# A change to a kernel

A Trainium2 kernel in raw Bass. Each change is traced through the code before it is run; then its result is given, and at the end why.

## The inputs

From the reference program:

~~~python
kernel_name = 'mk_flamingo_gated_d1_seqx_r8_ae8b08'
~~~

The reference program's inputs, by name, type and shape:

~~~text
x: float32 [128, 64, 128]
ctx_1024: float32 [128, 64, 128]
mask_BxS2_ik0: int32 [128, 64]
g_xattn: float32 [1]
g_ffn: float32 [1]
L0_xattn_WQ: float32 [128, 128]
L0_xattn_WK: float32 [128, 128]
L0_xattn_WV: float32 [128, 128]
L0_xattn_WO: float32 [128, 128]
L0_ffn_gate_w: float32 [8, 128]
L0_ffn_gate_b: float32 [8]
L0_ffn_w1: float32 [8, 128, 128]
L0_ffn_b1: float32 [8, 128]
L0_ffn_w3: float32 [8, 128, 128]
L0_ffn_b3: float32 [8, 128]
L0_ffn_w2: float32 [8, 128, 128]
L0_ffn_b2: float32 [8, 128]
L0_ffn_ws1: float32 [256, 128]
L0_ffn_bs1: float32 [256]
L0_ffn_ws3: float32 [256, 128]
L0_ffn_bs3: float32 [256]
L0_ffn_ws2: float32 [128, 256]
L0_ffn_bs2: float32 [128]
~~~

## The kernel

This version passes the check below. Parts that the changes do not touch are left out, as marked.

~~~python
import concourse.bass as bass
from concourse import mybir
from contextlib import ExitStack
BATCH, SEQ, DIM, HEADS = 128, 64, 128, 16
DK = DIM // HEADS
EXPERTS, INTER, TOPK, SHARED = 8, 128, 2, 256
TOKENS = BATCH * SEQ
TILE = 128
TILES = TOKENS // TILE
UT = 2
UNITS = TILES // UT
UTOK = UT * TILE
UB = UTOK // SEQ
HALF = SEQ // 2
NEG = -1.0e30
EPS = 1e-5
SCORE_SCALE = float(DK) ** -0.5
HG = 4
# ... lines 19 to 25 stand in the diff
ETILE = 256
REGION = TOKENS + ETILE
SPARE = EXPERTS * REGION
ETILES = (TOPK * TOKENS // ETILE + EXPERTS - 1 + 1) // 2 * 2
# ... lines 30 to 36 stand in the diff
    def __init__(self, k, first, units):
        self.k, self.first, self.units = k, first, units
        self.last = first + units - 1
        self.tiles = UT * units
        self.place = first % RING
        self.slots = slice(self.place * UT, (self.place + units) * UT)
        assert self.place + units <= RING
def all_groups():
    first, found = 0, []
    for k, units in enumerate(GROUP_UNITS):
# ... lines 47 to 50 left out
GROUPS = all_groups()
GROUP_OF = [g for g in GROUPS for _ in range(g.units)]
ENDING = {g.last: g for g in GROUPS}
def rows_sent(u):
    return 16 * TOPK * UT * (u // RING + 1)
def copies_landed(g):
    return 16 * sum(1 for o in GROUPS if o.place == g.place and o.k <= g.k)
def is_unit(n):
    return 0 <= n < UNITS
class Links:
    def __init__(self, engine, sem):
        self.engine, self.sem, self.count = engine, sem, 0
    def done(self, ins):
        ins.then_inc(self.sem, 1)
        self.count += 1
    def wait(self, apart=False):
        if apart:
            wait_apart(self.engine, (self.sem, self.count))
        else:
            self.engine.wait_ge(self.sem, self.count)
def wait_apart(engine, *waits):
    for s, v in waits:
        engine.wait_ge(s, v)
    engine.nop(nofuse=True)
def spread(ap, axis, n):
    wide = ap.unsqueeze(axis)
    shape = list(wide.shape)
    shape[axis] = n
    return wide.broadcast_to(shape)
def build_program(nc, x, inputs_t, mask, attention_w, shared_w, experts, consts, dest_rows, pad_rows, out):
    f32, bf16, i32, u32 = mybir.dt.float32, mybir.dt.bfloat16, mybir.dt.int32, mybir.dt.uint32
    ALU, ACT, AX = mybir.AluOpType, mybir.ActivationFunctionType, mybir.AxisListType
    routed = nc.dram_tensor("routed_rows", [SPARE + SPARES * ETILE, ROW], f32, kind="Internal").ap()
    results = nc.dram_tensor("expert_results", [TOPK * TOKENS + PADS * ETILE, DIM], f32, kind="Internal").ap()
    ctx = ExitStack()
    with ctx:
        def sb(name, shape, dt=f32):
            return ctx.enter_context(nc.sbuf_tensor(name, shape, dt))
        def sem(name):
            return ctx.enter_context(nc.semaphore(name))
        X = sb("X", [128, TILES, DIM])
        X2T = sb("X2T", [128, TOKENS])
        CST = sb("CST", [128, consts.shape[1]])
        DEST = sb("DEST", [128, TOPK, TILES], i32)
        at = {}
        pos = 0
# ... lines 97 to 103 stand in the diff
        ONES = sb("ONES", [128, 128], bf16)
        BASE = sb("BASE", [128, EXPERTS], bf16)
        TG = sb("TG", [128, 2])
        NM, MASKED = sb("NM", [128, TILES]), sb("MASKED", [128, TILES])
        CARRY = sb("CARRY", [128, EXPERTS], bf16)
        AW = sb("AW", [128, attention_w.shape[1]])
        WQ_IN, WK, WV, WO = (AW[:, i * DIM:(i + 1) * DIM] for i in range(4))
        GW, GB = AW[:, 4 * DIM:4 * DIM + EXPERTS], AW[:, 4 * DIM + EXPERTS:4 * DIM + 2 * EXPERTS]
# ... lines 112 to 116 left out
        BS = SW[:, 2 * SHARED + SHARED // 128 * DIM:2 * SHARED + SHARED // 128 * DIM + 4].rearrange("p (w c) -> p w c", w=2)
# ... lines 118 to 121 left out
        BANKS = ctx.enter_context(nc.psum_tensor("BANKS", [128, 8, 512], f32))
        PS = [BANKS[:, i, :] for i in range(8)]
        with ExitStack() as own:
            def sa(name, shape, dt=f32):
                return own.enter_context(nc.sbuf_tensor(name, shape, dt))
# ... lines 127 to 140 left out
            PT = sa("PT", [128, 4, 512])
# ... lines 142 to 154 left out
            PF = sa("PF", [128, GT, TOPK])
            IDX = sa("IDX", [128, TOPK, RING * UT], i32)
            STAGE = sa("STAGE", [128, TOPK, RING * UT, ROW])
# ... lines 158 to 163 stand in the diff
            scattered = [sem(f"scattered{r}") for r in range(RING)]
            stage_in = [sem(f"stage_in{r}") for r in range(RING)]
            (stat1, stat2, rs_done, qk_ready, qk_out, v_ready, v_out, s_ready, filled, sub_done, exp_done, t_ready, pt_out,
             pv_ready, norm_done, turned, at_out, x2t_out, t1_ready, op_done, lg_done, resid, xn2_done, nl_done, e_done, w_done, oh_done,
             carry_done, idx_done, stage_dest, dve_own, pool_own) = (sem(n) for n in (
                 "stat1", "stat2", "rs_done", "qk_ready", "qk_out", "v_ready", "v_out", "s_ready", "filled", "sub_done", "exp_done",
# ... lines 170 to 182 stand in the diff
            HT = sa("HT", [128, 2, 2, ETILE])
            YB = sa("YB", [128, 2, 2, DIM])
            YW = sa("YW", [128, 2, 2, 2, DIM])
            SGS = sa("SGS", [128, 2, UTOK])
            HS = sa("HS", [128, 2, 2, UTOK])
            ZB = sa("ZB", [128, UT, DIM])
            TX, H, SH, ZP, YP = PS[0], PS[1:3], PS[3:5], PS[5], PS[6:8]
            SH_EARLY = (PS[0:2], PS[2:4])
            tiles_in = [sem(f"tiles_in{b}") for b in range(SLOTS)]
            sent = [sem(f"sent{b}") for b in range(SLOTS)]
            (count_ready, counts_known, meta_done, padded, tx_ready, tx_out, h_ready, sg_done, ht_done, y_ready, yb_done, yw_done,
             sh_ready, sgs_done, hs_done, z_ready, zb_done, x_done) = (sem(n) for n in (
                 "count_ready", "counts_known", "meta_done", "padded", "tx_ready", "tx_out", "h_ready", "sg_done", "ht_done", "y_ready",
# ... lines 196 to 209 stand in the diff
                return slice(u * UT, (u + 1) * UT)
            def slots_of(u):
                g = GROUP_OF[u]
                return range((u - g.first) * UT, (u - g.first + 1) * UT)
            def ring_of(u):
# ... lines 215 to 244 stand in the diff
            def _(sp):
                def load_x(u):
                    sp.dma_start(X[:, tiles_of(u), :], x[:, tiles_of(u), :]).then_inc(x_in[u % 2], 16)
                def load_t(u):
                    sp.dma_start(XCT[:, u % 2, :, :], inputs_t[:, u * 2 * UTOK:(u + 1) * 2 * UTOK]).then_inc(t_in[u % 2], 16)
# ... lines 250 to 256 left out
                def step(n):
# ... lines 258 to 261 left out
                    if is_unit(e):
                        sp.wait_ge(qk_out, e + 1)
                        if e >= 2:
                            sp.wait_ge(s_ready, e - 1)
                        for j in range(HG):
                            sp.dma_start(KB[j::HG, e % 2, j, :], QK[j::HG, 2, :]).then_inc(kb_in[e % 2], 16)
# ... lines 268 to 303 stand in the diff
                pe.wait_ge(consts_in, 16)
                pe.wait_ge(weights_in, 16)
                nc.tensor.matmul(M1[:, 0:DIM], CENTRE, WQ_IN, start=True, stop=True).then_inc(wq_raw, 1)
# ... lines 307 to 323 left out
                def turn(u, p, half):
                    for g in (2 * half, 2 * half + 1):
                        for c in range(2):
                            o = 256 * (g % 2) + 128 * c
                            if p is PH:
                                cols = PH[:, u % 2, g, 128 * c:128 * c + 128]
                            else:
                                cols = PL[:, u % 2, g, 2 * c:2 * c + 2, :]
                            last = nc.tensor.transpose(T[half][:, o:o + 128], cols, ident)
                    last.then_inc(t_ready, 1)
                def p_v(u, t):
                    for hp in range(HEADS // 2):
                        for b in range(UB):
                            q = slice(32 * b, 32 * b + 32)
                            o = 128 * (hp % 4) + 32 * b
                            c = (t * (HEADS // 2) + hp) * VW
                            last = nc.tensor.matmul(M0[q, c:c + VW], PT[:, 2 * (1 - t) + hp // 4, o:o + 32],
# ... lines 341 to 347 stand in the diff
                    for t in range(g.tiles - 1):
                        nc.tensor.matmul(RANKS[:, (t + 1) * EXPERTS:c], ONES[:, :], spread(OHS[:, t, :], 1, g.tiles - 1 - t),
                                         start=False, stop=False)
                    return nc.tensor.matmul(RANKS[:, 0:c], ONES[:, :], spread(CARRY[:, :], 1, g.tiles), start=False, stop=True)
# ... lines 352 to 359 left out
                def inner_ahead(unit):
                    pe.wait_ge(sub_done, 2 * UNITS)
                    pe.wait_ge(x2t_out, unit + 1)
                    pe.wait_ge(shared_in, 16)
                    inner(SH_EARLY[unit], unit)
                def step(n):
# ... lines 366 to 373 left out
                    if is_unit(u):
                        pe.wait_ge(exp_done, 2 * u + 1)
                        if u >= 1:
                            pe.wait_ge(pt_out, 4 * u - 1)
# ... lines 378 to 385 stand in the diff
                        pe.wait_ge(norm_done, w + 1)
                        for t in range(UT):
                            last = nc.tensor.transpose(M0[:, t * TILE:(t + 1) * TILE], A[:, t, :], ident)
                    if is_unit(v):
                        pe.wait_ge(xn2_done, v + 1)
# ... lines 391 to 425 left out
                    if is_unit(v):
                        pe.wait_ge(x2t_out, v + 1)
                        for t in range(UT):
                            last = nc.tensor.matmul(LOGITS[:, t * EXPERTS:(t + 1) * EXPERTS],
# ... lines 430 to 439 stand in the diff
                        pe.wait_ge(qk_out, e + 1)
                        for t in range(UT):
                            last = nc.tensor.matmul(M1[:, t * DIM:(t + 1) * DIM], XCT[:, e % 2, 1, t * TILE:(t + 1) * TILE], WV,
# ... lines 443 to 450 stand in the diff
                            last = nc.tensor.matmul(ZP[:, t * DIM:(t + 1) * DIM], HS[:, par, c, t * TILE:(t + 1) * TILE],
                                                    WS2[:, c, :], start=(c == 0), stop=(c == 1))
                    last.then_inc(z_ready, 1)
# ... lines 454 to 504 left out
            def _(act):
# ... lines 506 to 511 left out
                def copy(dst, src):
                    return nc.scalar.activation(dst, src, ACT.Copy)
                def p_out(u, c):
                    act.wait_ge(t_ready, 4 * u + c + 1)
                    if c == 0 and u >= 1:
                        act.wait_ge(pv_ready, u)
                    copy(PT[:, c, :], T[c % 2][:, :]).then_inc(pt_out, 1)
# ... lines 519 to 523 left out
                def step(n):
# ... lines 525 to 548 left out
                    if is_unit(e):
                        act.wait_ge(v_ready, e + 1)
                        for b in range(2):
                            for j in range(2):
                                copy(VX[SEQ * j:SEQ * j + SEQ, e % VBUFS, :, b, :, DK * j:DK * j + DK],
# ... lines 554 to 572 stand in the diff
                        nc.scalar.activation(SGS[:, c, :], banks[0][:, c * UTOK:(c + 1) * UTOK], ACT.Silu,
                                             bias=BS[:, 0, c:c + 1]).then_inc(sgs_done, 1)
                def early_step(m):
                    if m < EARLY:
# ... lines 577 to 582 stand in the diff
                    if is_step(it, j):
                        for p in range(2):
                            act.wait_ge(h_ready, 2 * n + p + 1)
                            nc.scalar.activation(SG[:, p, :], H[p][:, 0:ETILE], ACT.Silu, bias=WB[:, j % SLOTS, p, 384:385]).then_inc(sg_done, 1)
# ... lines 587 to 599 left out
            def _(dve):
# ... lines 601 to 621 left out
                def statistics(u, st, mv, done):
                    for t in range(UT):
                        last = nc.vector.bn_stats(st[:, t, :], X[:, u * UT + t, :])
                    own_v.done(last)
                    own_v.wait(apart=True)
                    for t in range(UT):
                        last = nc.vector.bn_aggr(mv[:, t, :], st[:, t, :])
                    last.then_inc(done, 1)
                def softmax_shift(i):
                    own_v.done(nc.vector.tensor_reduce(out=MX[:, 1], in_=SCORES[:, :, 1], axis=AX.X, op=ALU.max))
                    own_v.wait()
                    nc.vector.tensor_tensor(PH[:, i % 2].rearrange("p g (h k) -> p g h k", h=HG), SCORES[:, :, 1],
                                            spread(MX[:, 1], 3, SEQ), ALU.subtract).then_inc(sub_done, 1)
                    own_v.done(nc.vector.tensor_reduce(out=MX[:, 0], in_=SCORES[:, :, 0, :, HALF:], axis=AX.X, op=ALU.max))
                    own_v.wait()
                    nc.vector.tensor_tensor(PL[:, i % 2, :, :, 0:HALF], SCORES[:, :, 0, :, HALF:],
# ... lines 638 to 655 stand in the diff
                    own_v.wait()
                    nc.vector.tensor_copy(IDX[:, :, g.slots].rearrange("p s t -> p t s"), PF[:, 0:n, :]).then_inc(idx_done, 1)
                    nc.vector.scalar_tensor_tensor(
                        out=STAGE[:, :, g.slots, DIM].rearrange("p s t -> p t s"), in0=EX[:, 0:n, EXPERTS:], scalar=TG[:, 1:2],
                        in1=spread(RZ[:, 0:n], 2, TOPK), op0=ALU.mult, op1=ALU.mult).then_inc(w_done, 1)
                def choose_tiles(v):
                    slots = slots_of(v)
                    dve.wait_ge(lg_done, v + 1)
                    for s in slots:
                        ins = nc.vector.max(LM[:, s, EXPERTS:], LM[:, s, 0:EXPERTS])
                    own_v.done(ins)
                    own_v.wait()
                    for s in slots:
                        ins = nc.vector.max_index(I8[:, s, :], LM[:, s, EXPERTS:], LM[:, s, 0:EXPERTS])
                    own_v.done(ins)
                def choose(g):
                    n = g.tiles
                    nc.vector.tensor_tensor(NL[:, 0:n, :], LM[:, 0:n, 0:EXPERTS + TOPK],
                                            LM[:, 0:n, EXPERTS:EXPERTS + 1].broadcast_to([128, n, EXPERTS + TOPK]), ALU.subtract
                                            ).then_inc(nl_done, 1)
                    own_v.wait()
                    own_v.done(nc.vector.tensor_tensor(OH[:, 0:n], spread(spread(iota8, 1, TOPK), 1, n),
                                                       spread(I8[:, 0:n, 0:TOPK], 3, EXPERTS), ALU.is_equal))
                    own_v.wait()
                    nc.vector.tensor_tensor(OHS[:, 0:n, :], OH[:, 0:n, 0, :], OH[:, 0:n, 1, :], ALU.add).then_inc(oh_done, 1)
# ... lines 681 to 705 stand in the diff
                    if is_unit(i):
                        dve.wait_ge(s_ready, i + 1)
                        softmax_shift(i)
# ... lines 709 to 728 left out
                        choose_tiles(v)
                    if g:
                        place(g)
# ... lines 732 to 750 stand in the diff
                        dve.wait_ge(sgs_done, 2 * m + c + 1)
                        nc.vector.scalar_tensor_tensor(out=HS[:, par, c, :], in0=banks[1][:, c * UTOK:(c + 1) * UTOK], scalar=BS[:, 1, c:c + 1],
                                                       in1=SGS[:, c, :], op0=ALU.add, op1=ALU.mult).then_inc(hs_done, 1)
# ... lines 754 to 794 left out
            def _(pool):
                own_p = Links(pool, pool_own)
                pool.wait_ge(dest_in, 16)
                pool.wait_ge(setup, SETUP)
                queue = []
                def scatter(g, s, t):
# ... lines 801 to 843 stand in the diff
                    b, turn = slot(j - 1)
                    n = SLOTS * it + j - 1
                    for p in range(2):
# ... lines 847 to 854 left out
        with ExitStack() as own:
# ... lines 856 to 888 left out
            def _(act):
                def body(it, b, first):
                    n = it * NB + b
                    act.wait_ge(out_ready, n + 1)
# ... lines 893 to 899 stand in the diff
    tables = {
        "ident": np.eye(128),
# ... lines 902 to 908 stand in the diff
        "base": (p[:, None] == 0) * np.arange(EXPERTS)[None, :] * REGION,
        "centre": np.eye(DIM) - 1.0 / DIM,
    }
    consts = np.concatenate([tables[n].astype(np.float32) for n, _ in CONST_WIDTHS], axis=1)
    dest = np.arange(TOPK)[None, :, None] * TOKENS + p[:, None, None] * TILES + np.arange(TILES)[None, None, :]
    pad = np.zeros((PADS * ETILE, ROW), np.float32)
# ... lines 915 to 924 left out
    consts, dest, pad = shape_constants(np)
# ... lines 926 to 957 left out
    rows = np.asarray(r.results[0]["out"]).reshape(UB, HALF, UNITS, UT, DIM)
    return np.ascontiguousarray(rows.transpose(2, 0, 3, 1, 4)).reshape(BATCH, SEQ, DIM)
~~~

## The check

Each version is built for the chip and then run in the instruction-level simulator with its race detector on. The run must end, and the outputs must be finite and agree with the reference within bounds. A version can fail by a data race, a semaphore race, a deadlock, NaN or inf, wrong values, a read of memory that it has not written, or a refusal by the build. The simulator fills memory that was never written with NaN and refuses most reads of bytes that still belong to an earlier tile.

## Change 1, to the kernel above

~~~diff
--- before.py
+++ after.py
@@ -19,7 +19,8 @@
 VW = 2 * DK + 2
 VBUFS = 4
 SETUP = 4 + 3 * 4 + 7
-GROUP_UNITS = (4,) * 6 + (2, 2, 1, 1, 1, 1)
+GROUP_UNITS = (4,) * 4 + (2,) * 3 + (1,) * 10
+PER_STEP = 5
 GT = UT * max(GROUP_UNITS)
 RING = 12
 ROW = DIM + 2
@@ -30,7 +31,9 @@
 SPARES = ETILES - TOPK * TOKENS // ETILE
 PADS = EXPERTS + SPARES
 WROW = 3 * INTER + 2 + DIM
-EARLY = 6
+EARLY = 5
+UNSHARED = (0, 1, 5, 9, 13, 17, 21, 25, 29)
+AHEAD = 3
 SLOTS = 8
 CG = 4
 class Group:
@@ -97,7 +100,7 @@
         for name, width in CONST_WIDTHS:
             at[name] = CST[:, pos:pos + width]
             pos += width
-        ident, iota8, tri8, iota_tiles, CENTRE = (at[n] for n in ("ident", "iota8", "tri8", "iota_tiles", "centre"))
+        ident, iota8, tri8, iota_pairs, CENTRE = (at[n] for n in ("ident", "iota8", "tri8", "iota_pairs", "centre"))
         IB = sb("IB", [128, 128], bf16)
         TRI = sb("TRI", [128, HALF], bf16)
         RANK = sb("RANK", [128, 128], bf16)
@@ -158,6 +161,8 @@
             S, T, M0, M1 = PS[0:4], PS[4:6], PS[6], PS[7]
             SCORES = BANKS[:, 0:4, :].rearrange("p g (t h k) -> p g t h k", t=UT, h=HG)
             LOGITS, RANKS = T[1][:, UTOK:UTOK + UT * EXPERTS], T[1][:, UTOK + UT * EXPERTS:UTOK + UT * EXPERTS + GT * EXPERTS]
+            LAST_WO, LAST_LOGITS, LAST_RANKS = (M1, T[1]), T[0][:, 0:UT * EXPERTS], M1[:, UTOK:UTOK + GT * EXPERTS]
+            LAST_COUNT = T[1][:, 0:EXPERTS]
             x_in = [sem("x_in0"), sem("x_in1")]
             t_in = [sem("t_in0"), sem("t_in1")]
             kb_in = [sem("kb_in0"), sem("kb_in1")]
@@ -170,13 +175,13 @@
                  "t_ready", "pt_out", "pv_ready", "norm_done", "turned", "at_out", "x2t_out", "t1_ready", "op_done", "lg_done", "resid",
                  "xn2_done", "nl_done", "e_done", "w_done", "oh_done", "carry_done", "idx_done", "stage_dest",
                  "dve_own", "pool_own"))
-            CI, NTI, NTF = sa("CI", [1, EXPERTS], i32), sa("NTI", [1, EXPERTS], i32), sa("NTF", [1, EXPERTS])
-            UPTO, INC, SKIP = sa("UPTO", [1, EXPERTS, EXPERTS]), sa("INC", [1, EXPERTS]), sa("SKIP", [1, EXPERTS])
-            PAST = sa("PAST", [1, ETILES, EXPERTS])
-            PSKIP = sa("PSKIP", [1, ETILES, EXPERTS])
-            EOF = sa("EOF", [1, ETILES])
-            ROF, RO2 = sa("ROF", [1, ETILES]), sa("RO2", [1, ETILES])
-            META = sa("META", [1, ETILES, 2], i32)
+            a_turned, x_turned, wo_ready, logits_ready, ranks_ready = (sem(n) for n in (
+                "a_turned", "x_turned", "wo_ready", "logits_ready", "ranks_ready"))
+            CI, NTI, NTF = sa("CI", [128, EXPERTS], i32), sa("NTI", [128, EXPERTS], i32), sa("NTF", [128, EXPERTS])
+            UPTO, INC, SKIP = sa("UPTO", [128, EXPERTS, EXPERTS]), sa("INC", [128, EXPERTS]), sa("SKIP", [128, EXPERTS])
+            PAST, PSKIP = sa("PAST", [128, 2, EXPERTS]), sa("PSKIP", [128, 2, EXPERTS])
+            EOF, ROF, RO2 = sa("EOF", [128, 2]), sa("ROF", [128, 2]), sa("RO2", [128, 2])
+            META = sa("META", [128, 2, 2], i32)
             XB = sa("XB", [128, SLOTS, 2, 2, ROW])
             XTB = XCT[:, :, :, :].rearrange("p a b c -> p a (b c)")
             SG = sa("SG", [128, 2, ETILE])
@@ -196,14 +201,17 @@
                  "yb_done", "yw_done", "sh_ready", "sgs_done", "hs_done", "z_ready", "zb_done", "x_done"))
             block = own.enter_context(nc.Block())
             def run(step):
-                for n in range(-2, UNITS + 4):
+                for n in range(-2, UNITS):
                     step(n)
+            END = UNITS - 1
+            LAST = [GROUP_OF[END - 3 + k] for k in range(4)]
+            assert all(g.units == 1 for g in LAST)
             def count(n, first, last):
                 return min(max(n - first + 1, 0), last - first + 1)
             def turns(n):
-                return count(n, 2, UNITS + 2)
+                return count(n, 2, UNITS - 1)
             def t1_uses(n):
-                return count(n, 2, UNITS + 3)
+                return count(n, 2, UNITS - 1)
             def stats_taken(n):
                 return count(n, -1, UNITS + 1)
             def tiles_of(u):
@@ -215,30 +223,27 @@
                 return range(u % RING * UT, u % RING * UT + UT)
             def placing(n):
                 return ENDING.get(n - 4)
+            SP_PADS, ACT_PADS = (0, 2, 4, 6, 7), (1, 3, 5)
             def run_early(step):
                 for m in range(EARLY + 1):
                     step(m)
             STEPS = ETILES // 2
-            OWN = (0, 1, 2, 4, 5, 6)
-            OWN_LAST = (1, 2)
-            TURNS = STEPS // SLOTS
-            assert UNITS - EARLY == TURNS * len(OWN) + len(OWN_LAST) and len(OWN_LAST) <= STEPS % SLOTS
+            SHARED_STEPS = [n for n in range(STEPS) if n not in UNSHARED]
+            assert len(SHARED_STEPS) == UNITS - EARLY
             WITHIN = "the expert's number is capped, and the lists and spare tiles hold every row that follows from the counts"
             def run_b(engine, step):
                 for n in range(-1, STEPS + 1):
                     step(*(divmod(n, SLOTS) if n >= 0 else (0, -1)))
             def is_step(it, j):
-                return (not isinstance(it, int)) or 0 <= SLOTS * it + j < STEPS
-            def own_steps(it):
-                return OWN_LAST if isinstance(it, int) and it == TURNS else OWN
+                return 0 <= SLOTS * it + j < STEPS
             def has_shared(it, j):
-                return j in own_steps(it)
+                return SLOTS * it + j in SHARED_STEPS
+            def shared_unit(it, j):
+                return EARLY + SHARED_STEPS.index(SLOTS * it + j)
             def own_par(it, j):
-                return own_steps(it).index(j) % 2
-            def shared_unit(it, j):
-                return EARLY + len(OWN) * it + own_steps(it).index(j)
+                return shared_unit(it, j) % 2
             def later(it, j, m):
-                return (not isinstance(it, int)) or SLOTS * it + j >= m
+                return SLOTS * it + j >= m
             def slot(j):
                 return j % SLOTS, j // SLOTS
             @block.sync
@@ -268,36 +273,50 @@
                     if is_unit(e + 2):
                         sp.wait_ge(v_ready, e + 1)
                         load_t(e + 2)
-                    if is_unit(w) and w in ENDING:
-                        g = ENDING[w]
-                        sp.wait_ge(xn2_done, w + 1)
-                        sp.dma_start(STAGE[:, 1, g.slots, 0:DIM], STAGE[:, 0, g.slots, 0:DIM]).then_inc(stage_in[g.place], 16)
+                    if w in ENDING:
+                        copy_rows(ENDING[w])
+                def copy_rows(g):
+                    sp.wait_ge(xn2_done, g.last + 1)
+                    sp.dma_start(STAGE[:, 1, g.slots, 0:DIM], STAGE[:, 0, g.slots, 0:DIM]).then_inc(stage_in[g.place], 16)
                 run(step)
+                copy_rows(LAST[2])
+                copy_rows(LAST[3])
                 sp.dma_start(routed[SPARE:, :], pad_rows[EXPERTS * ETILE:, :]).then_inc(padded, 16)
                 sp.wait_ge(counts_known, 1)
-                for e in range(0, EXPERTS, 2):
+                for e in SP_PADS:
                     rows = sp.value_load(CI[0:1, e:e + 1], min_val=0, max_val=TOKENS)
                     sp.dma_start(routed[bass.ds(rows + e * REGION, ETILE), :], pad_rows[e * ETILE:(e + 1) * ETILE, :]).then_inc(padded, 16)
                 sp.wait_ge(pv_ready, UNITS)
                 sp.wait_ge(meta_done, 1)
-                def expert_step(it, j):
-                    if not is_step(it, j):
-                        return
-                    b, turn = slot(j)
-                    if later(it, j, SLOTS):
-                        sp.wait_ge(sent[b], 64 * (it + turn))
-                    _, places = nc.values_load_multi_w_load_instructions(
-                        META[0:1, bass.ds((SLOTS * it + j) * 2, 2), :], engines=[mybir.EngineType.SP], min_val=0,
-                        max_val=SPARE + (SPARES - 1) * ETILE, skip_runtime_bounds_check_because=WITHIN)
+                def places_of(n):
+                    return nc.values_load_multi_w_load_instructions(
+                        META[n:n + 1, :, :], engines=[mybir.EngineType.SP], min_val=0,
+                        max_val=SPARE + (SPARES - 1) * ETILE, skip_runtime_bounds_check_because=WITHIN)[1]
+                def load_weights(b, places):
                     for p in range(2):
                         expert = nc.s_assert_within(places[2 * p + 1], 0, EXPERTS - 1, skip_runtime_bounds_check_because=WITHIN)
                         sp.dma_start(WB[:, b, p, :], experts[bass.ds(expert * 128, 128), :]).then_inc(tiles_in[b], 16)
-                    if not later(it, j, 1):
-                        sp.wait_ge(padded, 16 * (EXPERTS + 1))
-                        for u in range(UNITS - RING, UNITS):
-                            sp.wait_ge(scattered[u % RING], rows_sent(u))
+                def load_rows(b, places):
                     for p in range(2):
                         sp.dma_start(XB[:, b, p, :, :], routed[bass.ds(places[2 * p], ETILE), :].rearrange("(p a) c -> p a c", a=2)).then_inc(tiles_in[b], 16)
+                first_places = [places_of(n) for n in range(AHEAD)]
+                for n in range(AHEAD):
+                    load_weights(n, first_places[n])
+                sp.wait_ge(padded, 16 * (EXPERTS + 1))
+                for u in range(UNITS - RING, UNITS):
+                    sp.wait_ge(scattered[u % RING], rows_sent(u))
+                for n in range(AHEAD):
+                    load_rows(n, first_places[n])
+                def expert_step(it, j):
+                    n = SLOTS * it + j
+                    if not AHEAD <= n < STEPS:
+                        return
+                    b, turn = slot(j)
+                    if n >= SLOTS:
+                        sp.wait_ge(sent[b], 64 * (it + turn))
+                    places = places_of(n)
+                    load_weights(b, places)
+                    load_rows(b, places)
                 run_b(sp, expert_step)
             @block.tensor
             def _(pe):
@@ -341,7 +360,7 @@
                                                     VX[:, u % VBUFS, b // 2, b % 2, hp, :], start=True, stop=True,
                                                     tile_position=(0, 32 * b), skip_group_check=True)
                     return last
-                def ranks(g):
+                def ranks(g, RANKS=RANKS):
                     c = g.tiles * EXPERTS
                     nc.tensor.matmul(RANKS[:, 0:c], RANK[:, :], OHS[:, 0:g.tiles, :], start=True, stop=False)
                     nc.tensor.matmul(RANKS[:, 0:c], ONES[:, :], spread(BASE[:, :], 1, g.tiles), start=False, stop=False)
@@ -378,8 +397,6 @@
                         turn(u, PH, 0)
                     if n >= 3:
                         pe.wait_ge(resid, count(n - 1, 2, UNITS + 1))
-                    if n == UNITS + 3:
-                        pe.wait_ge(lg_done, UNITS)
                     if is_unit(u):
                         turn(u, PH, 1)
                     if is_unit(w):
@@ -430,10 +447,6 @@
                                                     X2T[:, v * UTOK + t * TILE:v * UTOK + (t + 1) * TILE], GW, start=True, stop=True)
                     if g or is_unit(w) or is_unit(v):
                         last.then_inc(t1_ready, 1)
-                    if w == UNITS - 1:
-                        inner_ahead(0)
-                    if v == UNITS - 1:
-                        inner_ahead(1)
                     if is_unit(u):
                         p_v(u, 0).then_inc(pv_ready, 1)
                     if is_unit(e):
@@ -443,8 +456,77 @@
                                                     start=True, stop=True)
                         last.then_inc(v_ready, 1)
                 run(step)
-                pe.wait_ge(carry_done, len(GROUPS))
-                nc.tensor.matmul(M1[:, 0:EXPERTS], ONES[:, :], CARRY[:, :], start=True, stop=True).then_inc(count_ready, 1)
+                def last_ranks(k):
+                    g = LAST[k]
+                    pe.wait_ge(oh_done, g.k + 1)
+                    pe.wait_ge(carry_done, g.k)
+                    ranks(g, LAST_RANKS).then_inc(ranks_ready, 1)
+                def last_turn_a(u):
+                    pe.wait_ge(norm_done, u + 1)
+                    for t in range(UT):
+                        last = nc.tensor.transpose(M0[:, t * TILE:(t + 1) * TILE], A[:, t, :], ident)
+                    last.then_inc(a_turned, 1)
+                def last_turn_x(u):
+                    pe.wait_ge(xn2_done, u + 1)
+                    for t, s in enumerate(ring_of(u)):
+                        last = nc.tensor.transpose(M0[:, UTOK + t * TILE:UTOK + (t + 1) * TILE], STAGE[:, 0, s, 0:DIM], ident)
+                    last.then_inc(x_turned, 1)
+                def last_wo(u):
+                    pe.wait_ge(at_out, u + 1)
+                    for t in range(UT):
+                        last = nc.tensor.matmul(LAST_WO[u - END + 1][:, t * DIM:(t + 1) * DIM], AT[:, t * TILE:(t + 1) * TILE], WO,
+                                                start=True, stop=True)
+                    last.then_inc(wo_ready, 1)
+                def last_logits(u):
+                    pe.wait_ge(x2t_out, u + 1)
+                    for t in range(UT):
+                        last = nc.tensor.matmul(LAST_LOGITS[:, t * EXPERTS:(t + 1) * EXPERTS],
+                                                X2T[:, u * UTOK + t * TILE:u * UTOK + (t + 1) * TILE], GW, start=True, stop=True)
+                    last.then_inc(logits_ready, 1)
+                pe.wait_ge(exp_done, 2 * END + 1)
+                pe.wait_ge(pt_out, 4 * END - 1)
+                turn(END, PH, 0)
+                pe.wait_ge(resid, END - 1)
+                turn(END, PH, 1)
+                pe.wait_ge(v_out, 4 * UNITS)
+                last_ranks(0)
+                last_turn_a(END - 1)
+                last_turn_x(END - 2)
+                pe.wait_ge(exp_done, 2 * END + 2)
+                pe.wait_ge(filled, END + 1)
+                for half in range(2):
+                    pe.wait_ge(pt_out, 4 * END + 1 + half)
+                    turn(END, PL, half)
+                pe.wait_ge(op_done, LAST[0].k + 1)
+                last_wo(END - 1)
+                pe.wait_ge(x2t_out, END - 1)
+                pe.wait_ge(pt_out, 4 * END + 2)
+                p_v(END, 1)
+                pe.wait_ge(pt_out, 4 * END + 3)
+                last_logits(END - 2)
+                pe.wait_ge(pt_out, 4 * END + 4)
+                p_v(END, 0).then_inc(pv_ready, 1)
+                pe.wait_ge(resid, END)
+                last_ranks(1)
+                last_turn_a(END)
+                last_wo(END)
+                last_turn_x(END - 1)
+                pe.wait_ge(lg_done, END - 1)
+                last_logits(END - 1)
+                inner_ahead(0)
+                pe.wait_ge(op_done, LAST[1].k + 1)
+                last_ranks(2)
+                pe.wait_ge(x2t_out, END)
+                last_turn_x(END)
+                pe.wait_ge(lg_done, END)
+                last_logits(END)
+                inner_ahead(1)
+                pe.wait_ge(op_done, LAST[2].k + 1)
+                last_ranks(3)
+                pe.wait_ge(resid, UNITS)
+                for t in range(UT):
+                    nc.tensor.matmul(LAST_COUNT, ONES[:, :], OHS[:, t, :], start=(t == 0), stop=False)
+                nc.tensor.matmul(LAST_COUNT, ONES[:, :], CARRY[:, :], start=False, stop=True).then_inc(count_ready, 1)
                 def outer(par):
                     for t in range(UT):
                         for c in range(2):
@@ -554,19 +636,46 @@
                                      M1[SEQ * b:SEQ * b + SEQ, 0:UT * DIM].rearrange("p (t h c) -> p t h c", t=UT, c=2 * DK)
                                      [:, :, :, DK * j:DK * j + DK]).then_inc(v_out, 1)
                     if is_unit(w):
-                        act.wait_ge(rs_done, stats_taken(n))
-                        act.wait_ge(resid, w + 1)
-                        if w >= RING:
-                            act.wait_ge(scattered[w % RING], rows_sent(w - RING))
-                        for t, s in enumerate(ring_of(w)):
-                            ins = nc.scalar.activation(STAGE[:, 0, s, 0:DIM], X[:, w * UT + t, :], ACT.Identity,
-                                                       bias=NB[:, t:t + 1], scale=RS[:, UT + t:UT + t + 1])
-                        ins.then_inc(xn2_done, 1)
+                        normalise(w)
+                def normalise(w):
+                    act.wait_ge(rs_done, stats_taken(w + 2))
+                    act.wait_ge(resid, w + 1)
+                    if w >= RING:
+                        act.wait_ge(scattered[w % RING], rows_sent(w - RING))
+                    for t, s in enumerate(ring_of(w)):
+                        ins = nc.scalar.activation(STAGE[:, 0, s, 0:DIM], X[:, w * UT + t, :], ACT.Identity,
+                                                   bias=NB[:, t:t + 1], scale=RS[:, UT + t:UT + t + 1])
+                    ins.then_inc(xn2_done, 1)
+                def exponents(g):
+                    act.wait_ge(nl_done, g.k + 1)
+                    nc.scalar.activation(EX[:, 0:g.tiles, :], NL[:, 0:g.tiles, :], ACT.Exp).then_inc(e_done, 1)
+                def last_a_out(k):
+                    act.wait_ge(a_turned, k + 1)
+                    copy(AT[:, :], M0[:, 0:UTOK]).then_inc(at_out, 1)
+                def last_x_out(v):
+                    act.wait_ge(x_turned, v - END + 3)
+                    copy(X2T[:, v * UTOK:(v + 1) * UTOK], M0[:, UTOK:2 * UTOK]).then_inc(x2t_out, 1)
                 run(step)
-                act.wait_ge(counts_known, 1)
-                for e in range(1, EXPERTS, 2):
-                    rows = act.value_load(CI[0:1, e:e + 1], min_val=0, max_val=TOKENS)
-                    act.dma_start(routed[bass.ds(rows + e * REGION, ETILE), :], pad_rows[e * ETILE:(e + 1) * ETILE, :]).then_inc(padded, 16)
+                exponents(LAST[0])
+                p_out(END, 0)
+                p_out(END, 1)
+                last_a_out(0)
+                last_x_out(END - 2)
+                p_out(END, 2)
+                p_out(END, 3)
+                normalise(END - 1)
+                exponents(LAST[1])
+                last_a_out(1)
+                last_x_out(END - 1)
+                exponents(LAST[2])
+                normalise(END)
+                last_x_out(END)
+                exponents(LAST[3])
+                def pad():
+                    act.wait_ge(counts_known, 1)
+                    for e in ACT_PADS:
+                        rows = act.value_load(CI[0:1, e:e + 1], min_val=0, max_val=TOKENS)
+                        act.dma_start(routed[bass.ds(rows + e * REGION, ETILE), :], pad_rows[e * ETILE:(e + 1) * ETILE, :]).then_inc(padded, 16)
                 def gate(banks, m):
                     act.wait_ge(sh_ready, m + 1)
                     for c in range(2):
@@ -577,6 +686,8 @@
                         if m >= 1:
                             act.wait_ge(hs_done, 2 * m)
                         gate(SH_EARLY[m % 2], m)
+                    if m == 1:
+                        pad()
                 run_early(early_step)
                 def expert_step(it, j):
                     n = SLOTS * it + j
@@ -638,18 +749,20 @@
                                             spread(MX[:, 0], 3, HALF), ALU.subtract).then_inc(sub_done, 1)
                     nc.vector.tensor_copy(PL[:, i % 2, :, :, HALF:].rearrange("p g h k -> p (g h) k"),
                                           spread(spread(MASKED[:, i * UT:i * UT + 1], 1, HEADS), 3, HALF)).then_inc(filled, 1)
-                def take_indices(g):
+                def take_indices(g, RANKS=RANKS):
                     return nc.vector.tensor_tensor(OP[:, 0:g.tiles], OH[:, 0:g.tiles],
                                                    spread(RANKS[:, 0:g.tiles * EXPERTS].rearrange("p (t e) -> p t e", e=EXPERTS), 2, TOPK),
                                                    ALU.mult)
                 def place(g):
                     n = g.tiles
-                    own_v.done(nc.vector.reduce_sum(CNT[:, :], OH[:, 0:n].rearrange("p t s e -> p e t s"), AX.XY))
+                    if g is not LAST[3]:
+                        own_v.done(nc.vector.reduce_sum(CNT[:, :], OH[:, 0:n].rearrange("p t s e -> p e t s"), AX.XY))
                     dve.wait_ge(e_done, g.k + 1)
                     own_v.done(nc.vector.reduce_sum(Z[:, 0:n], EX[:, 0:n, 0:EXPERTS], AX.X))
                     dve.wait_ge(xn2_done, g.last + 1)
                     own_v.wait()
-                    nc.vector.tensor_tensor(CARRY[:, :], CARRY[:, :], CNT[:, :], ALU.add).then_inc(carry_done, 1)
+                    if g is not LAST[3]:
+                        nc.vector.tensor_tensor(CARRY[:, :], CARRY[:, :], CNT[:, :], ALU.add).then_inc(carry_done, 1)
                     own_v.done(nc.vector.reciprocal(RZ[:, 0:n], Z[:, 0:n]))
                     dve.wait_ge(op_done, g.k + 1)
                     own_v.done(nc.vector.reduce_sum(PF[:, 0:n, :], OP[:, 0:n], AX.X))
@@ -681,25 +794,53 @@
                 def chain(ins):
                     own_v.done(ins)
                     own_v.wait()
-                def count_tiles():
+                def list_tiles():
                     dve.wait_ge(counts_known, 1)
                     chain(nc.vector.tensor_scalar(NTI[:, :], CI[:, :], float(ETILE - 1), None, ALU.add))
                     chain(nc.vector.tensor_scalar(NTI[:, :], NTI[:, :], ETILE.bit_length() - 1, None, ALU.arith_shift_right))
                     chain(nc.vector.tensor_copy(NTF[:, :], NTI[:, :]))
+                    own_v.done(nc.vector.tensor_scalar(SKIP[:, :], NTF[:, :], -float(ETILE), float(REGION), ALU.mult, ALU.add))
                     chain(nc.vector.tensor_tensor(UPTO[:, :, :], spread(NTF[:, :], 1, EXPERTS),
-                                                  tri8[0:1, :].rearrange("p (a b) -> p a b", a=EXPERTS), ALU.mult))
+                                                  tri8.rearrange("p (a b) -> p a b", a=EXPERTS), ALU.mult))
                     chain(nc.vector.reduce_sum(INC[:, :], UPTO[:, :, :], AX.X))
-                    chain(nc.vector.tensor_scalar(SKIP[:, :], NTF[:, :], -float(ETILE), float(REGION), ALU.mult, ALU.add))
-                def find_experts():
-                    chain(nc.vector.tensor_tensor(PAST[:, :, :], spread(iota_tiles[0:1, :], 2, EXPERTS), spread(INC[:, :], 1, ETILES), ALU.is_ge))
-                    chain(nc.vector.tensor_tensor(PSKIP[:, :, :], PAST[:, :, :], spread(SKIP[:, :], 1, ETILES), ALU.mult))
-                def list_tiles():
-                    chain(nc.vector.reduce_sum(EOF[:, :], PAST[:, :, :], AX.X))
+                    chain(nc.vector.tensor_tensor(PAST[:, :, :], spread(iota_pairs, 2, EXPERTS), spread(INC[:, :], 1, 2), ALU.is_ge))
+                    own_v.done(nc.vector.reduce_sum(EOF[:, :], PAST[:, :, :], AX.X))
+                    chain(nc.vector.tensor_tensor(PSKIP[:, :, :], PAST[:, :, :], spread(SKIP[:, :], 1, 2), ALU.mult))
                     chain(nc.vector.reduce_sum(ROF[:, :], PSKIP[:, :, :], AX.X))
-                    chain(nc.vector.scalar_tensor_tensor(out=RO2[:, :], in0=iota_tiles[0:1, :], scalar=float(ETILE), in1=ROF[:, :],
+                    chain(nc.vector.scalar_tensor_tensor(out=RO2[:, :], in0=iota_pairs, scalar=float(ETILE), in1=ROF[:, :],
                                                          op0=ALU.mult, op1=ALU.add))
-                    chain(nc.vector.tensor_copy(META[:, :, 0], RO2[:, :]))
+                    own_v.done(nc.vector.tensor_copy(META[:, :, 0], RO2[:, :]))
+                    own_v.wait()
                     nc.vector.tensor_scalar(META[:, :, 1], EOF[:, :], float(EXPERTS - 1), None, ALU.min).then_inc(meta_done, 1)
+                def normalise_heads(u):
+                    dve.wait_ge(pv_ready, u + 1)
+                    heads = M0[:, 0:UT * 8 * VW].rearrange("p (h c) -> p h c", c=VW)
+                    own_v.done(nc.vector.reciprocal(R[:, :, :], heads[:, :, 2 * DK:VW]))
+                    own_v.wait()
+                    nc.vector.tensor_tensor(
+                        A[:, :, :].rearrange("p t (h j c) -> p (t h) j c", j=2, c=DK),
+                        heads[:, :, 0:2 * DK].rearrange("p h (j c) -> p h j c", j=2), spread(R[:, :, :], 3, DK),
+                        ALU.mult).then_inc(norm_done, 1)
+                def last_place(k):
+                    g = LAST[k]
+                    dve.wait_ge(ranks_ready, k + 1)
+                    take_indices(g, LAST_RANKS).then_inc(op_done, 1)
+                    place(g)
+                def last_residual(w):
+                    dve.wait_ge(wo_ready, w - END + 2)
+                    rows = X[:, tiles_of(w), :]
+                    nc.vector.scalar_tensor_tensor(
+                        out=rows, in0=LAST_WO[w - END + 1][:, 0:UTOK].rearrange("p (t d) -> p t d", t=UT), scalar=TG[:, 0:1],
+                        in1=rows, op0=ALU.mult, op1=ALU.add).then_inc(resid, 1)
+                    wait_apart(dve, (resid, w + 1), (rs_done, stats_taken(w + 1)))
+                    statistics(w, ST2, MV[:, UT:], stat2)
+                def last_choose(v):
+                    dve.wait_ge(logits_ready, v - END + 3)
+                    s = slots_of(v)
+                    nc.vector.tensor_tensor(LM[:, s.start:s.stop, 0:EXPERTS], LAST_LOGITS.rearrange("p (t e) -> p t e", t=UT),
+                                            spread(GB, 1, UT), ALU.add).then_inc(lg_done, 1)
+                    choose_tiles(v)
+                    choose(GROUP_OF[v])
                 def step(n):
                     e, f, i, u, w, v = n + 2, n + 1, n, n - 1, n - 2, n - 3
                     g = placing(n)
@@ -732,19 +873,20 @@
                     if v in ENDING:
                         choose(ENDING[v])
                     if is_unit(u):
-                        dve.wait_ge(pv_ready, u + 1)
-                        heads = M0[:, 0:UT * 8 * VW].rearrange("p (h c) -> p h c", c=VW)
-                        own_v.done(nc.vector.reciprocal(R[:, :, :], heads[:, :, 2 * DK:VW]))
-                        own_v.wait()
-                        nc.vector.tensor_tensor(
-                            A[:, :, :].rearrange("p t (h j c) -> p (t h) j c", j=2, c=DK),
-                            heads[:, :, 0:2 * DK].rearrange("p h (j c) -> p h j c", j=2), spread(R[:, :, :], 3, DK),
-                            ALU.mult).then_inc(norm_done, 1)
+                        normalise_heads(u)
                 run(step)
+                last_place(0)
+                last_residual(END - 1)
+                last_choose(END - 2)
+                normalise_heads(END)
+                last_place(1)
+                last_residual(END)
+                last_choose(END - 1)
+                last_place(2)
+                last_choose(END)
                 dve.wait_ge(count_ready, 1)
-                nc.vector.tensor_copy(CI[:, :], M1[0:1, 0:EXPERTS]).then_inc(counts_known, 1)
-                count_tiles()
-                find_experts()
+                nc.vector.tensor_copy(CI[:, :], LAST_COUNT).then_inc(counts_known, 1)
+                last_place(3)
                 list_tiles()
                 def shared_inner(banks, m, par):
                     for c in range(2):
@@ -801,43 +943,62 @@
                     nc.gpsimd.indirect_dma_start(
                         routed[:, :], bass.IndirectOffsetOnAxis(ap=IDX[:, s, g.slots.start + t:g.slots.start + t + 1], axis=0),
                         STAGE[:, s, g.slots.start + t, :], None).then_inc(scattered[g.place + t // UT], 16)
-                def step(n):
-                    e, f, i, u, w, v = n + 2, n + 1, n, n - 1, n - 2, n - 3
-                    g = placing(n)
-                    if is_unit(f) or is_unit(w):
-                        if is_unit(f):
-                            pool.wait_ge(stat1, f + 1)
+                def set_places(v):
+                    nc.gpsimd.tensor_copy(STAGE[:, :, ring_of(v).start:ring_of(v).stop, DIM + 1].bitcast(i32),
+                                          DEST[:, :, tiles_of(v)]).then_inc(stage_dest, 1)
+                def scale(n):
+                    f, w = n + 1, n - 2
+                    if is_unit(f):
+                        pool.wait_ge(stat1, f + 1)
+                    if is_unit(w):
+                        pool.wait_ge(stat2, w + 1)
+                    own = slice(0 if is_unit(f) else UT, 2 * UT if is_unit(w) else UT)
+                    own_p.done(nc.gpsimd.tensor_tensor(VE[:, own], MV[:, own, 1], EPSV[:, own], ALU.add))
+                    if is_unit(w):
+                        own_p.done(nc.gpsimd.tensor_scalar(NG[:, :], MV[:, UT:, 0], -1.0, None, ALU.mult))
+                        if w >= 1:
+                            pool.wait_ge(xn2_done, w)
+                    own_p.wait()
+                    own_p.done(nc.gpsimd.tensor_tensor(RS[:, own], VE[:, own], HALFNEG[:, own], ALU.pow))
+                    own_p.wait()
+                    if is_unit(w):
+                        ins = nc.gpsimd.tensor_tensor(NB[:, :], NG[:, :], RS[:, UT:], ALU.mult)
+                    if is_unit(f):
                         if is_unit(w):
-                            pool.wait_ge(stat2, w + 1)
-                        own = slice(0 if is_unit(f) else UT, 2 * UT if is_unit(w) else UT)
-                        own_p.done(nc.gpsimd.tensor_tensor(VE[:, own], MV[:, own, 1], EPSV[:, own], ALU.add))
-                        if is_unit(w):
-                            own_p.done(nc.gpsimd.tensor_scalar(NG[:, :], MV[:, UT:, 0], -1.0, None, ALU.mult))
-                            if w >= 1:
-                                pool.wait_ge(xn2_done, w)
-                        own_p.wait()
-                        own_p.done(nc.gpsimd.tensor_tensor(RS[:, own], VE[:, own], HALFNEG[:, own], ALU.pow))
-                        own_p.wait()
-                        if is_unit(w):
-                            ins = nc.gpsimd.tensor_tensor(NB[:, :], NG[:, :], RS[:, UT:], ALU.mult)
-                        if is_unit(f):
-                            if is_unit(w):
-                                own_p.done(ins)
-                            if f >= 2:
-                                pool.wait_ge(exp_done, 2 * f - 2)
-                            ins = nc.gpsimd.tensor_tensor(RQ[:, f % 2, :], RS[:, 0:UT], NM[:, tiles_of(f)], ALU.mult)
-                        ins.then_inc(rs_done, 1)
-                    if g:
-                        pool.wait_ge(xn2_done, g.last + 1)
-                        nc.gpsimd.tensor_copy(STAGE[:, :, g.slots, DIM + 1].bitcast(i32),
-                                              DEST[:, :, g.first * UT:g.first * UT + g.tiles]).then_inc(stage_dest, 1)
-                        queue.extend((g, s, t) for t in range(g.tiles) for s in range(TOPK))
-                    for _ in range(min(len(queue), 4 if n < UNITS - 5 else 6)):
+                            own_p.done(ins)
+                        if f >= 2:
+                            pool.wait_ge(exp_done, 2 * f - 2)
+                        ins = nc.gpsimd.tensor_tensor(RQ[:, f % 2, :], RS[:, 0:UT], NM[:, tiles_of(f)], ALU.mult)
+                    ins.then_inc(rs_done, 1)
+                    if is_unit(w - 1):
+                        set_places(w - 1)
+                def add_group(g):
+                    queue.extend((g, s, t) for t in range(g.tiles) for s in range(TOPK))
+                def send(count):
+                    for _ in range(min(len(queue), count)):
                         o, s, t = queue.pop(0)
                         if (s, t) == (0, 0):
-                            wait_apart(pool, (stage_dest, o.k + 1), (stage_in[o.place], copies_landed(o)), (w_done, o.k + 1), (idx_done, o.k + 1))
+                            wait_apart(pool, (stage_dest, o.last + 1), (stage_in[o.place], copies_landed(o)), (w_done, o.k + 1), (idx_done, o.k + 1))
                         scatter(o, s, t)
+                def step(n):
+                    if is_unit(n + 1) or is_unit(n - 2):
+                        scale(n)
+                    if placing(n):
+                        add_group(placing(n))
+                    send(PER_STEP)
                 run(step)
+                add_group(LAST[0])
+                send(len(queue))
+                scale(UNITS)
+                add_group(LAST[1])
+                send(2)
+                scale(UNITS + 1)
+                send(2)
+                pool.wait_ge(xn2_done, UNITS)
+                set_places(END)
+                add_group(LAST[2])
+                add_group(LAST[3])
+                send(len(queue))
                 def expert_step(it, j):
                     if not later(it, j, 1):
                         return
@@ -893,7 +1054,7 @@
                     act.dma_start(out[:, bass.ds(n * CG, CG), :], X[:, bass.ds(n * CG, CG), :]).then_inc(stored, 16)
                 run_c(act, body)
                 act.wait_ge(stored, 16 * CSTEPS)
-CONST_WIDTHS = (("ident", 128), ("same_place", 128), ("iota8", EXPERTS), ("tri8", EXPERTS * EXPERTS), ("iota_tiles", ETILES), ("tri", HALF), ("rank", 128),
+CONST_WIDTHS = (("ident", 128), ("same_place", 128), ("iota8", EXPERTS), ("tri8", EXPERTS * EXPERTS), ("iota_pairs", 2), ("tri", HALF), ("rank", 128),
                 ("ones", 128), ("base", EXPERTS), ("centre", DIM))
 def shape_constants(np):
     p = np.arange(128)
@@ -902,7 +1063,7 @@
         "same_place": p[:, None] % HALF == p[None, :] % HALF,
         "iota8": np.tile(np.arange(EXPERTS), (128, 1)),
         "tri8": np.tile((np.arange(EXPERTS)[None, :] <= np.arange(EXPERTS)[:, None]).reshape(1, -1), (128, 1)),
-        "iota_tiles": np.tile(np.arange(ETILES), (128, 1)),
+        "iota_pairs": 2 * p[:, None] + np.arange(2)[None, :],
         "tri": np.where(np.arange(HALF)[None, :] > p[:, None] % HALF, NEG, 0.0),
         "rank": p[:, None] < p[None, :],
         "ones": np.ones((128, 128)),
~~~

### Trace

1. The diff in order.
- Constants: `GROUP_UNITS` becomes 4×4, 3×2, 10×1; `EARLY` 6→5; new `UNSHARED`, `AHEAD`, `PER_STEP`.
- Tables: `iota_tiles` becomes `iota_pairs`, [128,2].
- PSUM: `LAST_WO` is M1 or T[1], `LAST_LOGITS` is in T[0], `LAST_RANKS` in M1 from column 256, `LAST_COUNT` in T[1].
- Five semaphores: `a_turned`, `x_turned`, `wo_ready`, `logits_ready`, `ranks_ready`. Tile-list buffers become 128 partitions tall.
- `run` stops at n=31. Shared steps come from `SHARED_STEPS`.
- SP: `copy_rows`, `places_of`, loads three steps ahead.
- PE, ACT, DVE, Pool: the last four pipeline steps are written out by hand.

2. Counts. 16+6+10 = 32 = UNITS. There are 17 groups; `LAST` is k=13..16, units 28..31, one unit each. Places 0,4,8,0,4,6,8,10,11,0,... stay within RING=12. ETILES = (64+7+1)//2*2 = 72, so STEPS = 36; 36-9 = 27 = 32-5, and the assertion holds. `shared_unit` at step 2 is 5, parity 1, following early unit 4 at parity 0.

3. Can Pool fall behind and stall the stage ring? Group 0 (16 scatters) joins at n=7 and is sent by n=10; `normalise(12)` runs at n=14. Group 3 joins at n=19 and ends at n=22; unit 24 needs unit 12 at n=26. From n=25 the queue left is 5,4,3,2,1,0,0. Unit 28 needs unit 16, added at n=21. No stall.

4. Is `STAGE[..., DIM+1]` written in time? `set_places(w-1)` follows `pool.wait_ge(xn2_done, w)`. That increment follows ACT's wait on the old scatter of the slot. After n=31 `stage_dest` is 29, which satisfies `o.last + 1` for LAST[0]. `scale(32)` gives 30, `scale(33)` gives 31, and the explicit `set_places(END)` gives 32. Closed.

5. Tail progress. `last_ranks(0)` needs oh_done 14 (choose(28) at n=31) and carry_done 13 (unit 27 placed at n=31). `last_place(0)` needs e_done from `exponents(LAST[0])`. `last_residual(30)` lets `scale(32)` run, making rs_done 34, which is `stats_taken(32)` for `normalise(30)`. `last_x_out(30)` waits x_turned 2. `normalise(31)` waits rs_done 35 from `scale(33)`. Before that Pool sends two of LAST[1], needing `last_place(1)`, whose inputs are unit 29's rows, exponents and ranks. The exponents come after `normalise(30)`, already released. Then `last_place(2)` needs xn2_done 31, and choose(31) needs `normalise(31)`. No cycle. `pad()` sits after gate(1), whose hs_done wait is on DVE work that does not wait for the pads.

6. Counting. LAST[3] adds nothing to CARRY; the final matmuls add its OHS for both tiles and then CARRY, after `last_ranks(3)` saw carry_done 16. T[1] is free by `pe.wait_ge(resid, UNITS)`. All 128 partitions get the total, so `META[n:n+1]` holds tiles 2n and 2n+1 as place, expert, place, expert. That agrees with `places[2 * p]` and `places[2 * p + 1]`.

7. T banks. `turn(END, PH, 1)` waits resid 30, as step n=32 did formerly. Logits of unit 29 go to T[0] after pt_out 127, when copy c=2 is out. `last_wo(END)` goes to T[1] after pt_out 128. These three writes are closed by those waits.

8. M1. `last_ranks(0)` writes columns from 256 after v_out 128. `last_wo(30)` writes columns 0 to 255 only after `pe.wait_ge(op_done, LAST[0].k + 1)`, although the columns are disjoint: this wait keeps PE out of the bank while DVE reads it. `last_ranks(1)` likewise waits resid 31. Closed.

9. M0, first tail pair. PE issues `last_turn_a(END - 1)`, writing `M0[:, 0:256]` with `last.then_inc(a_turned, 1)`, then directly `last_turn_x(END - 2)`, writing `M0[:, 256:512]`. Does anything hold the second until ACT has read the first? ACT runs `last_a_out(0)`: `act.wait_ge(a_turned, k + 1)`, then `copy(AT[:, :], M0[:, 0:UTOK])`. The only wait in `last_turn_x(29)` is xn2_done 30, which ACT raised in its step n=31, before `last_a_out(0)`. PE first waits on at_out 31 in `last_wo(END - 1)`, after the x transposes have been issued. Conversely ACT waits for x_turned only in `last_x_out`, after the copy. So the ACT read and the PE write are unordered, in one bank and all four quadrants.

10. Does the disjoint column range save it? By the Trainium skill's PSUM page, a TensorE write and a ScalarE read of the same bank and quadrant collide even on disjoint columns; the guard must be by bank × quadrant. The timing invites overlap: a_turned rises exactly when the next transposes start, and ACT may already be waiting for it.

11. The other M0 uses. `p_v(END, 1)` waits at_out 31 (inside `last_wo`) and x2t_out 30. `last_turn_a(31)` waits norm_done 32. `last_turn_x(30)` follows `last_wo(31)`, which waited at_out 32. `last_turn_x(31)` waits x2t_out 31. Only the first pair is open.

12. SP. `copy_rows` covers units 28 and 29 in the loop and 30 and 31 after it. XB rows load after the padded and scattered waits; early weights load after pv_ready 32 as before. The unprinted expert-step bodies cannot be checked against the new shared pattern.

13. Weighing. No cycle, wrong count or unwritten read appears in the printed lines. The one fault found is the M0 bank shared by ACT's `last_a_out(0)` and PE's `last_turn_x(29)`, with no semaphore between them. The forecast is a PSUM bank conflict reported as a race; the remaining doubt is whether it is judged by bank or by bytes.

Verdict before the run: it fails with a data race (chance of passing: 36 in 100).

### Result

The version failed with a data race.

~~~text
PsumBankConflict: PSUM bank conflict (core 0): Activation READ(BANKS) and the earlier PE WRITE(BANKS) both use PSUM bank 6, partitions 0-31, and nothing orders them: the earlier instruction is PE instruction #4095 and engine Activation is only synchronized with PE instructions through #4093.
Prior Instruction I-6521 :  PE Matmult out=[dt.float32@BANKS_set+3456:[[4096, 128], [1, 128]]] in=[dt.float32@CST_set:[[754, 128], [1, 128]], dt.float32@STAGE_set+1430:[[6240, 128], [1, 128]]] start_tensor_calc=True stop_tensor_calc=True is_transpose=True tile_size=(128, 128) tile_position=(0, 0)  update:S[x_turned]++1
Current Instruction I-8717 : ACT Activation wait:S[a_turned]>=1 out=[dt.float32@AT_set:[[256, 128], [1, 256]]] in=[dt.float32@BANKS_set+3072:[[4096, 128], [1, 256]], 0, 1, 0] func=ActivationFunctionType.Copy  update:S[at_out]++1
~~~

## Trying a fix

Step 9 found it. PE #4095, raising x_turned, is the second transpose of `last_turn_x(29)`: 3456 is bank 6, column 384. Activation's a_turned>=1 read starts at 3072, bank 6, column 0, and covers PE only through #4093, the last transpose of `last_turn_a(30)`.

~~~diff
--- before.py
+++ after.py
@@ -492,4 +492,5 @@
                 last_ranks(0)
                 last_turn_a(END - 1)
+                pe.wait_ge(at_out, END)
                 last_turn_x(END - 2)
                 pe.wait_ge(exp_done, 2 * END + 2)
~~~

The pipeline loop raises at_out 30 times and `last_a_out(0)` makes it 31, which is END, so the x transposes now follow ACT's read. That read needs only the PH turns, choose(28) and `last_turn_a(30)`, all earlier, so no cycle arises. The later M0 pairs already carry waits. The remaining risk is a second fault in the expert steps, whose bodies are partly left out and whose shared pattern changed. Chance of passing: 73 in 100.

The patched version passed the check.

The pass confirms that `pe.wait_ge(at_out, END)` cures the fault: the simulator reported no other; the version was not run on a chip. The x transposes and PE's later work now wait for ACT's copy. "raises at_out 30 times" rests on left-out lines; `last_wo(END - 1)` waits for the same 31. "needs only" is false: `p_out(END, 0)` also has `act.wait_ge(pv_ready, u)`, 31, raised by the earlier `p_v(30, 0)`.

## Why change 1 failed

The Trainium skill's PSUM page guards PSUM by bank and quadrant, so disjoint columns do not help. Before the change the loop's A transposes carried no increment of their own in the printed lines; likely one `turned` followed both sets. On a chip, if the accesses overlap, the page reports the error for TensorE writes against ScalarE reads in every measured execute, mostly with wrong data read. This kernel was not run on one.

The trace in hindsight. The forecast before the change was run was right. Steps 9 and 10 decided it, and both hold. The closing doubt in step 13, "whether it is judged by bank or by bytes", is settled: the message compares bank and partitions although the columns are disjoint. Step 12 left the unprinted expert bodies open; the patched version's pass gives no sign of a fault there in the simulator.

To carry over. When two engines use the same 32-partition quadrant of one PSUM bank, check that their accesses are ordered, even on disjoint columns and even where both only read; where one engine fills the bank in two halves, a semaphore that only announces the first half does not hold the second write back.
